# A change to a kernel

A Trainium2 kernel in raw Bass. Each change is traced through the code before it is run; then its result is given, and at the end why.

## The inputs

From the reference program:

~~~python
kernel_name = 'mk_perceiver_d2_seqx_r4_2c8ace'
~~~

The reference program's inputs, by name, type and shape:

~~~text
x: float32 [1, 128, 256]
ctx_768: float32 [1, 12544, 192]
mask_1x1xSxS2_bk0: bool [1, 1, 128, 12544]
L0_xattn_Wq: float32 [256, 256]
L0_xattn_bq: float32 [256]
L0_xattn_Wk: float32 [192, 256]
L0_xattn_bk: float32 [256]
L0_xattn_Wv: float32 [192, 256]
L0_xattn_bv: float32 [256]
L0_xattn_Wo: float32 [256, 256]
L0_xattn_bo: float32 [256]
L0_attn_Wk: float32 [64, 256]
L0_attn_Wv: float32 [64, 256]
L0_attn_Wq: float32 [64, 256]
L0_attn_Wg: float32 [1, 256]
L0_attn_bg: float32 [1]
L0_attn_Wo: float32 [256, 64]
L0_ffn_W1: float32 [1024, 256]
L0_ffn_b1: float32 [1024]
L0_ffn_W2: float32 [256, 1024]
L0_ffn_b2: float32 [256]
L1_xattn_ln_gamma: float32 [256]
L1_xattn_ln_beta: float32 [256]
L1_xattn_Wq: float32 [256, 1024]
L1_xattn_Wkv: float32 [192, 2048]
L1_xattn_Wo: float32 [1024, 256]
L1_xattn_bo: float32 [256]
L1_attn_Wq: float32 [256, 256]
L1_attn_Wk: float32 [256, 256]
L1_attn_Wv: float32 [256, 256]
L1_attn_Wo: float32 [256, 256]
L1_attn_alibi_slopes: float32 [16]
L1_attn_power: float32 [1]
L1_ffn_packed_weight: int32 [16384]
L1_ffn_weight_scale: float32 [1]
L1_ffn_bias: float32 [256]
~~~

## The kernel

This version passes the check below. Parts that the changes do not touch are left out, as marked.

~~~python
from contextlib import ExitStack
import numpy as np
import concourse.bass as bass
from concourse import mybir
F32 = mybir.dt.float32
F32R = mybir.dt.float32r
BF16 = mybir.dt.bfloat16
I32 = mybir.dt.int32
U8 = mybir.dt.uint8
ALU = mybir.AluOpType
ACT = mybir.ActivationFunctionType
AX_X = mybir.AxisListType.X
AX_XY = mybir.AxisListType.XY
P = 128
T = 128
C = 256
CKV = 192
S2 = 12544
H = 16
HQ = H * T
D0 = C // H
D1 = 64
INNER = H * D1
M0 = 64
FF = 4 * C
CH = 896
NCH = S2 // CH
TPC = CH // P
NB = CH // 2
HALVES = 2 * TPC
GROUPS = H // 2
NSUP = NCH // 2
WARM_UP = 4
TURN_WARM = 12
UNIT = 2 * P
NUNIT = S2 // UNIT
OUTER = 7
INNER_UNITS = NUNIT // OUTER
GROUP = 4
GK = GROUP * UNIT
NGROUP = 14
QUARTERS = 4
CLAMP = 10000.0
EPS_LN = 1e-5
BIG = 1.0e30
K_ID, K_TRI, K_ONE, K_DIST, K_SEL, K_HEAD = 0, 128, 256, 384, 512, 640
K_PAR = 648
K_COUNT = 650
K_HOT = 714
K_END = 745
R_BV0, R_BO0, R_B2, R_BO1, R_FB = range(5)
W_AH, W_AL, W_BH, W_BL = range(4)
X_AH, X_AL, X_B = range(3)
PAIRS = [(W_AH, X_AH), (W_AL, X_AH), (W_AH, X_AL), (W_BH, X_B), (W_BL, X_B)]
LIST = [["K0", "F", "K1", "S", "K2", "K3", "W", "m", "m", "m", "V0", "V1", "m", "m", "V2", "V3", "m", "m"]]
LIST += [["S", "m", "m", "m", "W", "m", "m"]] * 5
LIST += [["W", "R0", "R1", "V4", "V5", "V6", "R2", "R3", "L", "", "", "S"]]
UNITS = 2 * H
def steps():
    out, n, m = [], 0, 0
    for items in LIST:
        row = []
        for item in items:
            if item in ("S", "W"):
                row.append((item, 0, None))
                continue
            kind, i = item[:1], int(item[1:] or 0)
            if kind == "m":
                i, m = m, m + 1
            if kind:
                row.append((kind, i, n))
            n += 1
        out.append(row)
    return out, n
STEPS, USES = steps()
BANKS = 3
USED_BY = {n: (kind, i) for row in STEPS for kind, i, n in row if n is not None}
assert USES % BANKS == 0
def use_bank(n):
    return 5 + n % BANKS
def bank_of(kind, i):
    return use_bank(next(n for n, use in USED_BY.items() if use == (kind, i)))
def user_before(n):
    at = n - BANKS
    while at % USES not in USED_BY:
        at -= BANKS
    kind, i = USED_BY[at % USES]
    return kind, i, at < 0
# ... lines 89 to 91 left out
TURNS = ["x0", "o0", "x1", "x2", "x3", "x4", "o4", "x5"]
def turn(tag):
    return TURNS.index(tag) + 1
class Signals(dict):
# ... lines 96 to 98 left out
    def __missing__(self, name):
        self[name] = self.ctx.enter_context(self.nc.semaphore(name))
        return self[name]
def perceiver(nc, a, out):
    with ExitStack() as ctx:
        S = Signals(nc, ctx)
        def sb(name, shape, dt=F32):
            return ctx.enter_context(nc.sbuf_tensor(name, shape, dt))
        ps = ctx.enter_context(nc.psum_tensor("ps", [P, 8, 512], F32))
        raw = sb("raw", [P, 2, CH])
        ct = sb("ct", [P, 2, 3, CH], F32R)
        khl = sb("khl", [P, 2, 2, CH], F32R)
        ks = sb("ks", [P, 2 * GROUPS * CH], F32R)
        qp = sb("qp", [P, 2, 2, T], F32R)
        dm = sb("dm", [P, 2, 4, T], F32R)
# ... lines 114 to 118 left out
        pr = sb("pr", [P, 4, 1024])
# ... lines 120 to 123 left out
        wv0 = sb("wv0", [P, 4, C], F32R)
# ... lines 125 to 148 left out
        nsel = sb("nsel", [P, P], F32R)
# ... lines 150 to 155 left out
        cu2 = sb("cu2", [P, H, 2])
# ... lines 157 to 162 left out
        large = sb("large", [P, 1])
        clipf = sb("clipf", [1, 1], I32)
        cnt = sb("cnt", [P, 64])
# ... lines 166 to 169 left out
        wsum = sb("wsum", [P, 2])
# ... lines 171 to 197 left out
        fb = wraw_flat[:, 0:512].rearrange("p (h j) -> p h j", h=H)
# ... lines 199 to 208 left out
        ones = con[:, K_ONE:K_ONE + P]
        dist = con[:, K_DIST:K_DIST + P]
        headsel = con[:, K_HEAD:K_HEAD + 8]
        def bank(b, n=1):
            return ps[:, b:b + n, :].rearrange("p b n -> p (b n)")
        ctx_t = a["ctxT"]
        rows_d = nc.dram_tensor("maxima", (1, HQ), F32, kind="Internal").ap()
# ... lines 216 to 342 left out
        def _(pool):
            pool.sem_inc(S["e0_lo"], 1)
# ... lines 345 to 359 left out
            def split_lo0(c, b):
                pool.wait_ge(S["e0_hi"], c + 1)
                pool.wait_ge(S["e0_lo"], c + 1)
                nc.gpsimd.tensor_tensor(ct[:, b, X_AL, :], raw[:, 0, :], ct[:, b, X_AH, :].bitcast(F32),
                                        ALU.subtract).then_inc(S["e0_alo"], 1)
                pool.wait_ge(S["e0_alo"], c + 1)
                nc.gpsimd.tensor_tensor(ct[64:P, b, X_B, :], raw[64:P, 1, :],
                                        ct[64:P, b, X_B, :].bitcast(F32), ALU.subtract
                                        ).then_inc(S["e0_lo"], 1)
            def spread_half(c, b):
                pool.wait_ge(S["e0_chain"], 8 * c + 3)
                pool.wait_ge(S["e0_row"], 4 * c)
                carry_waits()
                nc.gpsimd.tensor_tensor(dm[:, :, :, :].rearrange("p k j q -> p (k j) q"),
                                        ident.unsqueeze(1).to_broadcast([P, 8, T]),
                                        mr[:, b, 0:8].bitcast(F32).unsqueeze(2).to_broadcast([P, 8, T]), ALU.mult
                                        ).then_inc(S["e0_dm_half"], 1)
            split_lo0(0, 0)
            pool.wait_ge(S["e0_lo"], 2)
            nc.gpsimd.memset(ks[96:P, 0:GROUPS * CH].bitcast(F32), 1.0).then_inc(S["ks_ones"], 1)
            pool.wait_ge(S["ks_ones"], 1)
            pool.wait_ge(S["qs_rows"], 192)
            spread_half(0, 0)
            pool.wait_ge(S["e0_dm_half"], 1)
            split_lo0(1, 1)
            pool.wait_ge(S["e0_lo"], 3)
# ... lines 386 to 388 left out
            while width > 1:
# ... lines 390 to 392 left out
                pool.wait_ge(S["mask_halved"], n)
            nc.gpsimd.memset(ks[96:P, GROUPS * CH:].bitcast(F32), 1.0).then_inc(S["ks_ones"], 1)
            pool.wait_ge(S["ks_ones"], 2)
            with pool.Fori(2, NCH, 2) as c:
                for b in range(2):
                    spread_half(c + b - 1, 1 - b)
                    split_lo0(c + b, b)
            spread_half(NCH - 1, 1)
            pool.wait_ge(S["e0_dm_half"], NCH)
            pool.wait_ge(S["thr"], 1)
            pool.wait_ge(S["ld_ffw"], 32)
            pool.wait_ge(S["e0_lo"], NCH + 1)
            for n in range(4):
                w, k = ffw[:, 1024 * n:1024 * n + 1024], n // 2
# ... lines 407 to 474 left out
        def _(act):
            act.sem_inc(S["e0_exp"], 2)
# ... lines 477 to 481 left out
            def xnT_copy(tag):
                transposed(tag, ps[:, 0, 0:2 * T], xnT[:, :, :].rearrange("p k t -> p (k t)"))
# ... lines 484 to 489 left out
            def split_hi0(c, b, half=None):
                if half != 1:
                    act.wait_ge(S["e0_raw"], 48 * (c + 1))
                    act.wait_ge(S["e0_vproj"], TPC * (c - 1))
                    nc.scalar.copy(ct[:, b, X_AH, :], raw[:, 0, :])
                if half != 0:
                    nc.scalar.copy(ct[:, b, X_B, :], raw[:, 1, :]).then_inc(S["e0_hi"], 1)
            def key_block_hi(c, i):
                t, n = i // 2, i % 2
                act.wait_ge(S["e0_kproj"], 4 * c + i + 1)
                nc.scalar.activation(khl[:, 0, t, n * NB:(n + 1) * NB], ps[:, bank_of("K", i), 0:NB], ACT.Identity,
                                     bias=bk0[:, t:t + 1]).then_inc(S["e0_khi"], 1)
            def value_tile(c, b, t):
                act.wait_ge(S["e0_vproj"], TPC * c + t + 1)
                nc.scalar.copy(v17_v[:, b, t, :, 0:D0],
                               ps[:, bank_of("V", t), 0:C].rearrange("p (h d) -> p h d", h=H)).then_inc(S["e0_v"], 1)
            def max_row(c, i):
                act.wait_ge(S["e0_row"], 4 * c + i + 1)
                nc.scalar.copy(qs[96:P, 512 * i:512 * i + 512], ps[96:P, bank_of("R", i), :]).then_inc(S["e0_top"], 1)
            def fall_spread(c):
                act.wait_ge(S["e0_fall"], c + 1)
                act.wait_ge(S["e0_factor"], c)
                nc.scalar.activation(fb, fall[:, :].unsqueeze(2).to_broadcast([P, H, 32]), ACT.Exp
                                     ).then_inc(S["e0_spread"], 1)
            def factor_copy(c):
                act.wait_ge(S["e0_factor"], c + 1)
                act.wait_ge(S["e0_scaled"], c)
                nc.scalar.copy(fs, ps[:, bank_of("F", 0), :]).then_inc(S["e0_factor_sb"], 1)
            act.wait_ge(S["e0_raw"], 48)
            nc.scalar.copy(ct[:, 0, X_AH, :], raw[:, 0, :])
            nc.scalar.copy(ct[:, 0, X_B, :], raw[:, 1, :]).then_inc(S["e0_hi"], 1)
            for i in range(4):
                key_block_hi(0, i)
            act.wait_ge(S["v_ones"], 2)
            for t in range(4):
                value_tile(0, 0, t)
            act.wait_ge(S["e0_raw"], 96)
            nc.scalar.copy(ct[:, 1, X_AH, :], raw[:, 0, :])
            nc.scalar.copy(ct[:, 1, X_B, :], raw[:, 1, :]).then_inc(S["e0_hi"], 1)
            for i in range(2):
                max_row(0, i)
            for t in range(4, TPC):
                value_tile(0, 0, t)
            for i in range(2, 4):
                max_row(0, i)
            fall_spread(0)
            def exponentials(c, b, t):
                for u in (2 * t, 2 * t + 1):
                    g = HALVES * c + u
                    act.wait_ge(S["e0_ok"], g + 1)
                    act.wait_ge(S["e0_score"], g + 29)
                    act.wait_ge(S["e0_pv"], g + 11)
                    nc.scalar.activation(pr[:, (HALVES * b + u) % 4, :], bank(2 * (u % 2), 2), ACT.Exp
                                         ).then_inc(S["e0_exp"], 1)
            exponentials(0, 0, 0)
            def chunk0(c, b, i2, nxt=True, split=True):
                for t in range(TPC):
                    for kind, i, n in STEPS[t]:
                        if kind == "S" and t < TPC - 1:
                            exponentials(c, b, t + 1)
                        elif kind == "F":
                            factor_copy(c)
                        elif not nxt:
                            continue
                        elif kind == "S":
                            fall_spread(c + 1)
                            exponentials(c + 1, 1 - b, 0)
                        elif kind == "K":
                            if i == 0:
                                act.wait_ge(S[f"e0_keys{b}"], 192 * (i2 + 1))
                                act.wait_ge(S["e0_head"], UNITS * (c + 1))
                            key_block_hi(c + 1, i)
                        elif kind == "V":
                            if i == 0:
                                act.wait_ge(S["e0_pv"], HALVES * (c + 1))
                            value_tile(c + 1, 1 - b, i)
                        elif kind == "R":
                            if i % 2 == 0:
                                act.wait_ge(S["e0_score"], HALVES * (c + 1) + 27 + i // 2)
                                act.wait_ge(S["e0_row_out"], 16 * (c + 1))
                            max_row(c + 1, i)
                    if split and t == 0:
                        split_hi0(c + 2, b)
# ... lines 573 to 575 left out
            chunk0(NCH - 2, 0, NSUP - 1, split=False)
            chunk0(NCH - 1, 1, NSUP - 1, nxt=False, split=False)
            act.wait_ge(S["e0_pv"], HALVES * NCH + 14)
            nc.scalar.copy(oacc[:, :, :].rearrange("p a q -> p (a q)"), ps[:, 4, :]).then_inc(S["o0_read"], 1)
            def onT_copy(tag):
                transposed(tag, ps[:, 0, 0:2 * T], onT[:, :, :].rearrange("p k t -> p (k t)"))
# ... lines 582 to 671 left out
        def _(dve):
            V = nc.vector
# ... lines 674 to 718 left out
            V.tensor_copy(nsel[:, :], con[:, K_SEL:K_SEL + P]).then_inc(S["nsel"], 1)
# ... lines 720 to 729 left out
            dve.sem_inc(S["qp"], 1)
# ... lines 731 to 734 left out
            def key_block_lo(c, i):
                t, n = i // 2, i % 2
                dve.wait_ge(S["e0_khi"], 4 * c + i + 1)
                V.scalar_tensor_tensor(khl[:, 1, t, n * NB:(n + 1) * NB], ps[:, bank_of("K", i), 0:NB],
                                       bk0[:, t:t + 1], khl[:, 0, t, n * NB:(n + 1) * NB].bitcast(F32),
                                       ALU.add, ALU.subtract).then_inc(S["e0_klo"], 1)
            def unit_max(c, m, n):
                h, half = unit_of(m)[4], unit_of(m)[3]
                if m % 16 == 0:
                    dve.wait_ge(S["e0_chain"], 8 * c)
                dve.wait_ge(S["e0_head"], UNITS * c + m + 1)
                V.tensor_reduce(cu2[:, h, half:half + 1], ps[:, use_bank(n), 0:NB], AX_X, ALU.max
                                ).then_inc(S["e0_red"], 1)
            def half_maxima(c, b, z):
                part = slice(8 * z, 8 * z + 8)
                done = 8 * c + 3 * z
                dve.wait_ge(S["e0_red"], UNITS * c + 16 * z + 16)
                V.tensor_tensor(cm[:, part], cu2[:, part, 0], cu2[:, part, 1], ALU.max).then_inc(S["e0_chain"], 1)
                dve.wait_ge(S["e0_chain"], done + 1)
                V.tensor_tensor(mx[:, part], mx[:, part], cm[:, part], ALU.max).then_inc(S["e0_chain"], 1)
                dve.wait_ge(S["e0_chain"], done + 2)
                V.tensor_scalar(mr[:, b, part], mx[:, part], CLAMP, -CLAMP, ALU.min, ALU.max
                                ).then_inc(S["e0_chain"], 1)
                if z == 0:
                    return
                dve.wait_ge(S["e0_chain"], done + 3)
                dve.wait_ge(S["e0_row"], 4 * c + 2 * z)
                V.tensor_tensor(dm[:, :, :, :].rearrange("p k j q -> p (k j) q"),
                                ident.unsqueeze(1).to_broadcast([P, 8, T]),
                                mr[:, b, part].bitcast(F32).unsqueeze(2).to_broadcast([P, 8, T]), ALU.mult
                                ).then_inc(S["e0_dm"], 1)
            def after_maxima(c, b):
                done = 8 * c + 6
                V.tensor_reduce(peak[:, :], mr[:, b, :].bitcast(F32), AX_X, ALU.max, apply_absolute_value=True
                                ).then_inc(S["e0_chain"], 1)
                dve.wait_ge(S["e0_spread"], c)
                V.tensor_tensor(fall[:, :], mr[:, 1 - b, :].bitcast(F32), mr[:, b, :].bitcast(F32), ALU.subtract
                                ).then_inc(S["e0_fall"], 1)
                dve.wait_ge(S["e0_chain"], done + 1)
                dve.wait_ge(S["e0_flag"], c)
                V.tensor_scalar(large[:, :], peak[:, :], 0.9 * CLAMP, None, ALU.is_ge).then_inc(S["e0_chain"], 1)
                dve.wait_ge(S["e0_chain"], done + 2)
                dve.sem_inc(S["e0_large"], 1)
            def clip_flag(c):
                dve.wait_ge(S["e0_flag"], c + 1)
                V.tensor_scalar(clipf[:, :], ps[0:1, bank_of("L", 0), 0:1], 0.5, None, ALU.is_gt
                                ).then_inc(S["e0_clipf"], 1)
                dve.wait_ge(S["e0_clipf"], c + 1)
                dve.sem_inc(S["carried_clip"], 1)
                return dve.value_load(clipf[0:1, 0:1], min_val=0, max_val=1)
            def prepare(c, b, t, flag):
                for kind, i, n in STEPS[t]:
                    if kind == "S" and (t < TPC - 1 or c < NCH):
                        clip(c - 1 + (t + 1) // TPC, (t + 1) % TPC, flag)
                    elif c == NCH:
                        if kind == "K" and i == 1:
                            rescale(c - 1)
                    elif kind == "K":
                        key_block_lo(c, i)
                        if i == 1 and c > 0:
                            rescale(c - 1)
                    elif kind == "m":
                        unit_max(c, i, n)
                        if i == 18:
                            half_maxima(c, b, 0)
                        if i == UNITS - 1:
                            half_maxima(c, b, 1)
                            after_maxima(c, b)
                    elif kind == "L":
                        flag = clip_flag(c)
                        with dve.If(flag < 1):
                            dve.sem_inc(S["e0_ok"], HALVES)
                            dve.sem_inc(S["clip_min"], HALVES)
                            dve.sem_inc(S["clip_max"], HALVES)
                return flag
            def rescale(c):
                dve.wait_ge(S["e0_factor_sb"], c + 1)
                dve.wait_ge(S["e0_pv"], HALVES * c + 14)
                V.tensor_tensor(ps[:, 4, :], ps[:, 4, :], fs, ALU.mult).then_inc(S["e0_scaled"], 1)
            def clip_half(c, u):
                k, z = HALVES * c + u, u % 2
                s = bank(2 * z, 2)
                if u == 0:
                    dve.wait_ge(S["e0_nm"], 16 * c + 16)
                dve.wait_ge(S["e0_score"], k + 29)
                V.scalar_tensor_tensor(s, nm[:, 1024 * z:1024 * z + 1024], CLAMP, s, ALU.add, ALU.min
                                       ).then_inc(S["clip_min"], 1)
                dve.wait_ge(S["clip_min"], k + 1)
                V.scalar_tensor_tensor(s, nm[:, 1024 * z:1024 * z + 1024], -CLAMP, s, ALU.add, ALU.max
                                       ).then_inc(S["clip_max"], 1)
                dve.wait_ge(S["clip_max"], k + 1)
                dve.sem_inc(S["e0_ok"], 1)
            def clip(c, t, flag):
                if flag is not None:
                    with dve.If(flag > 0):
                        clip_half(c, 2 * t)
                        clip_half(c, 2 * t + 1)
            flag = None
            for c in range(-1, NCH):
                for t in range(TPC):
                    flag = prepare(c + 1, (c + 1) % 2, t, flag)
                    if c == NCH - 1 and t == 0:
                        dve.wait_ge(S["ld_ffw"], 32)
                        for k in range(2):
                            V.tensor_reduce(wsum[:, k:k + 1], ffw[:, 2048 * k:2048 * k + 2048], AX_X, ALU.add,
                                            apply_absolute_value=True).then_inc(S["wsum"], 1)
                if c == 1:
                    dve.wait_ge(S["mask_halved"], 5)
                    words = mflat4[:, :].rearrange("p (u w) -> p u w", w=UNIT // 4)
                    V.tensor_reduce(cnt[:, 0:NUNIT], words[:, :, 0:2], AX_X, ALU.max).then_inc(S["mask_any"], 1)
# ... lines 845 to 1078 left out
        def _(pe):
            mm = nc.tensor.matmul
            pe.sem_inc(S["e0_score"], 28)
# ... lines 1082 to 1106 left out
            def bank_free(c, n):
                kind, i, earlier = user_before(n)
                x = c - 1 if earlier else c
                if kind == "K":
                    pe.wait_ge(S["e0_klo"], 4 * x + i + 1)
                elif kind == "F":
                    pe.wait_ge(S["e0_factor_sb"], c)
                elif kind == "m":
                    pe.wait_ge(S["e0_red"], UNITS * x + i + 1)
                elif kind == "V":
                    pe.wait_ge(S["e0_v"], TPC * x + i + 1)
                elif kind == "R":
                    pe.wait_ge(S["e0_top"], 4 * x + i + 1)
                elif kind == "L":
                    pe.wait_ge(S["e0_clipf"], x + 1)
            def project0(c, b, i, n):
                t, half = i // 2, i % 2
                if i == 0:
                    pe.wait_ge(S["e0_lo"], c + 2)
                dst = ps[:, use_bank(n), 0:NB]
                for j, (w, xx) in enumerate(PAIRS):
                    last = mm(dst, wk0[:, w, t * P:(t + 1) * P], ct[:, b, xx, half * NB:(half + 1) * NB],
                              start=(j == 0), stop=(j == 4))
                last.then_inc(S["e0_kproj"], 1)
            def values0(c, b, t, n):
                for j, (w, xx) in enumerate(PAIRS):
                    last = mm(ps[:, use_bank(n), 0:C], ct[:, b, xx, t * P:(t + 1) * P], wv0[:, w, :],
                              start=(j == 0), stop=(j == 4))
                last.then_inc(S["e0_vproj"], 1)
            def unit_scores(c, m, n):
                t, r, e, half, h = unit_of(m)
                if m % 16 == 0:
                    pe.wait_ge(S["e0_khi"], 4 * c + 2 * t + 2)
                part = slice(32 * r, 32 * r + 32)
                mm(ps[:, use_bank(n), 0:NB], qp[part, t, e, :], khl[part, 0, t, half * NB:(half + 1) * NB],
                   start=True, stop=True).then_inc(S["e0_head"], 1)
            def minus_max_row(c, i, n):
                if i // 2 == 0:
                    pe.wait_ge(S["e0_dm_half"], c + 1)
                else:
                    pe.wait_ge(S["e0_dm"], c + 1)
                mm(ps[:, use_bank(n), :], nsel[:, :], dm[:, i % 2, :, :].rearrange("p j q -> p (j q)"),
                   start=True, stop=True).then_inc(S["e0_row"], 1)
            def factors(c, n):
                pe.wait_ge(S["e0_spread"], c + 1)
                for k in range(4):
                    last = mm(ps[:, use_bank(n), k * T:(k + 1) * T], fb[:, 4 * k:4 * k + 4, :].rearrange("p h j -> p (h j)"),
                              ident, start=True, stop=True)
                last.then_inc(S["e0_factor"], 1)
            def large_sum(c, n):
                pe.wait_ge(S["e0_large"], c + 1)
                mm(ps[:, use_bank(n), 0:1], ones, large[:, :], start=True, stop=True).then_inc(S["e0_flag"], 1)
            def tile(c, b, count, t, ones=2):
                for z in range(2):
                    if t == 0:
                        pe.wait_ge(S["ks_ones"], ones)
                        pe.wait_ge(S[f"e0_keys{b}"], 192 * count)
                        pe.wait_ge(S["e0_top"], 4 * c + 2 * z + 2)
                    scores0(c, b, 2 * t + z)
            def weigh_tile(c, b, t):
                if t == 0:
                    pe.wait_ge(S["e0_scaled"], c + 1)
                for z in range(2):
                    weigh0(c, b, 2 * t + z)
            def step0(c, b, count, t, first=False, only=None):
                x, xb = c + 1, 1 - b
                for kind, i, n in STEPS[t]:
                    if kind == "S" and not first:
                        if t < TPC - 1:
                            tile(c, b, count, t + 1)
                        elif only is None:
                            tile(c + 1, 1 - b, count + b, 0)
                    elif kind == "W" and not first:
                        weigh_tile(c, b, t)
                    elif kind not in "SW":
                        prepare(x, xb, kind, i, n, first, only)
            def prepare(c, b, kind, i, n, first, only):
                if only and kind not in only or first and kind == "F":
                    return
                if not (first and n < BANKS):
                    if first and user_before(n)[0] == "F":
                        pass
                    else:
                        bank_free(c, n)
                if kind == "K":
                    project0(c, b, i, n)
                elif kind == "F":
                    factors(c - 1, n)
                elif kind == "m":
                    unit_scores(c, i, n)
                elif kind == "V":
                    values0(c, b, i, n)
                elif kind == "R":
                    minus_max_row(c, i, n)
                elif kind == "L":
                    large_sum(c, n)
            def scores0(c, b, u):
                z, t = u % 2, u // 2
                pe.wait_ge(S["e0_exp"], HALVES * c + u + 1)
                for k in range(4):
                    gg = 4 * z + k
                    last = mm(ps[:, 2 * z + k // 2, (k % 2) * 256:(k % 2) * 256 + 256],
                              ks_v[:, b, gg, t * P:(t + 1) * P], qs[:, gg * 256:gg * 256 + 256],
                              start=True, stop=True)
                last.then_inc(S["e0_score"], 1)
            def weigh0(c, b, u):
                z, t = u % 2, u // 2
                pe.wait_ge(S["e0_exp"], HALVES * c + u + 3)
                pe.wait_ge(S["e0_v"], TPC * c + t + 1)
                for k in range(8):
                    h = 8 * z + k
                    j = h % 4
                    last = mm(ps[32 * j:32 * j + 17, 4, (h // 4) * T:(h // 4 + 1) * T],
                              v17_v[:, b, t, h, :], pr[:, (HALVES * b + u) % 4, k * T:(k + 1) * T],
                              start=False, stop=True, skip_group_check=True)
                last.then_inc(S["e0_pv"], 1)
            pe.wait_ge(S["w0_lo"], 1)
            pe.wait_ge(S["qp"], 1)
            pe.wait_ge(S["zero"], 1)
            mm(ps[:, 4, :], zero[:, 0:P], zero[:, :], start=True, stop=True).then_inc(S["e0_pv"], 14)
            pe.wait_ge(S["nsel"], 1)
            for t in range(TPC):
                step0(-1, 1, None, t, first=True)
            pe.wait_ge(S["qs_rows"], 192)
            tile(0, 0, 1, 0, ones=1)
            with pe.Fori(0, (NCH - 2) // 2) as i2:
                for b in range(2):
                    for t in range(TPC):
                        step0(2 * i2 + b, b, i2 + 1, t)
            for t in range(TPC):
                step0(NCH - 2, 0, NSUP, t)
            for t in range(TPC):
                step0(NCH - 1, 1, NSUP, t, only="F")
                if t == 1:
                    pe.wait_ge(S["e0_red"], UNITS * NCH)
                    pe.wait_ge(S["e0_top"], 4 * NCH)
                    pe.wait_ge(S["e0_v"], TPC * NCH)
                    pe.wait_ge(S["e0_clipf"], NCH)
                    pe.wait_ge(S["mask_any"], 1)
                    mm(ps[0:NUNIT, 5, 4:5], cnt[:, 0:NUNIT], ones[:, 0:1], start=True, stop=True)
                    pe.wait_ge(S["wsum"], 2)
                    mm(ps[:, 5, 2:4], ones, wsum[:, :], start=True, stop=True).then_inc(S["sums_ps"], 1)
# ... lines 1249 to 1469 left out
def kernel(**inputs):
# ... lines 1471 to 1518 left out
    a = {k: nc.dram_tensor("in_" + k, v.shape, mybir.dt.from_np(v.dtype), kind="ExternalInput").ap()
         for k, v in feed.items()}
    out = nc.dram_tensor("out", (1, T, C), F32, kind="ExternalOutput").ap()
# ... lines 1522 to 1525 left out
~~~

## The check

Each version is built for the chip and then run in the instruction-level simulator with its race detector on. The run must end, and the outputs must be finite and agree with the reference within bounds. A version can fail by a data race, a semaphore race, a deadlock, NaN or inf, wrong values, a read of memory that it has not written, or a refusal by the build. The simulator fills memory that was never written with NaN and refuses most reads of bytes that still belong to an earlier tile. The race detector takes semaphore waits and drains, with what follows from them, as order. Queue order serves between TensorE's matmuls and transposes, except in the row-tile case below; on another engine it does not order a compute instruction's write after an earlier compute instruction's read, whatever the distance. It also counts as data races, when nothing orders them, two engines on one PSUM bank and 32-partition quadrant, reads included; two matmuls from different row tiles of one tiling mode into one bank and quadrant; and two Pool instructions in which different Q7 cores both read or both write the same 16 partitions, the cores being counted from each operand's start partition. A wait on an engine's compute instruction covers its earlier compute instructions. Most reads of SBUF or PSUM bytes last written under another tensor's name are refused, padding included.

## Change 1, to the kernel above

~~~diff
--- before.py
+++ after.py
@@ -52,40 +52,60 @@
 W_AH, W_AL, W_BH, W_BL = range(4)
 X_AH, X_AL, X_B = range(3)
 PAIRS = [(W_AH, X_AH), (W_AL, X_AH), (W_AH, X_AL), (W_BH, X_B), (W_BL, X_B)]
-LIST = [["K0", "F", "K1", "S", "K2", "K3", "W", "m", "m", "m", "V0", "V1", "m", "m", "V2", "V3", "m", "m"]]
-LIST += [["S", "m", "m", "m", "W", "m", "m"]] * 5
-LIST += [["W", "R0", "R1", "V4", "V5", "V6", "R2", "R3", "L", "", "", "S"]]
+ORDER = (
+    "F V V X S S W W m m m V V H H S S m m m W W m m m S S m m m W W m m m S S m m m W W m m m S S m "
+    "m m W W m m m S S m m m W W m m K K W W R R K K V V V R R L _ _ E S S "
+).split()
+EARLY_KEYS, EARLY_UNITS = 4, 0
 UNITS = 2 * H
-def steps():
-    out, n, m = [], 0, 0
-    for items in LIST:
-        row = []
-        for item in items:
-            if item in ("S", "W"):
-                row.append((item, 0, None))
-                continue
-            kind, i = item[:1], int(item[1:] or 0)
-            if kind == "m":
-                i, m = m, m + 1
-            if kind:
-                row.append((kind, i, n))
-            n += 1
-        out.append(row)
-    return out, n
-STEPS, USES = steps()
-BANKS = 3
-USED_BY = {n: (kind, i) for row in STEPS for kind, i, n in row if n is not None}
-assert USES % BANKS == 0
-def use_bank(n):
-    return 5 + n % BANKS
+def order():
+    out, seen, uses = [], dict.fromkeys("SWKVRmHFXEL", 0), 0
+    for word in ORDER:
+        kind = "m" if word[0] == "u" else word[0]
+        ring = 5 + uses % 3
+        uses += word[0] in "mKVRFL_"
+        if kind == "_":
+            continue
+        n = seen[kind]
+        seen[kind] = n + 1
+        if kind == "S":
+            later, i = divmod(n + 2, HALVES)
+            banks = (2 * (i % 2), 2 * (i % 2) + 1)
+        elif kind == "W":
+            later, i, banks = 0, n, ()
+        elif kind == "K":
+            later, i = divmod(n + EARLY_KEYS, 4)
+            later, banks = later + 1, (ring,)
+        elif kind == "m":
+            later, i = divmod(n + EARLY_UNITS, UNITS)
+            later, banks = later + 1, (int(word[1]),) if word[0] == "u" else (ring,)
+        elif kind in "FX":
+            later, i, banks = int(seen["W"] > 0), 0, (ring,) if kind == "F" else ()
+        elif kind == "H":
+            later, i, banks = 2, n, ()
+        else:
+            later, i, banks = 1, n, () if kind == "E" else (ring,)
+        out.append((kind, i, banks, later))
+    assert uses % 3 == 0
+    return out
+STEPS = order()
+USERS = {b: [at for at, step in enumerate(STEPS) if b in step[2]] for b in (0, 1, 2, 3, 5, 6, 7)}
+def done_in(c):
+    return [(at, kind, i, banks, later) for at, (kind, i, banks, later) in enumerate(STEPS)
+            if not isinstance(c, int) or 0 <= c + later < NCH]
+def user_before(c, at, b):
+    users, back = USERS[b], 0
+    k = users.index(at)
+    while not isinstance(c, int) or c - back >= -2:
+        k -= 1
+        if k < 0:
+            k, back = len(users) - 1, back + 1
+        kind, i, _, later = STEPS[users[k]]
+        if not isinstance(c, int) or 0 <= c - back + later < NCH:
+            return kind, i, later - back
+    return None
 def bank_of(kind, i):
-    return use_bank(next(n for n, use in USED_BY.items() if use == (kind, i)))
-def user_before(n):
-    at = n - BANKS
-    while at % USES not in USED_BY:
-        at -= BANKS
-    kind, i = USED_BY[at % USES]
-    return kind, i, at < 0
+    return next(banks[0] for k, n, banks, _ in STEPS if (k, n) == (kind, i))
 def unit_of(m):
     t, r, e, n = m // 16, m % 4, m // 4 % 2, m // 8 % 2
     return t, r, e, n, 8 * t + 2 * r + e
@@ -378,11 +398,11 @@
             pool.wait_ge(S["e0_lo"], 2)
             nc.gpsimd.memset(ks[96:P, 0:GROUPS * CH].bitcast(F32), 1.0).then_inc(S["ks_ones"], 1)
             pool.wait_ge(S["ks_ones"], 1)
+            split_lo0(1, 1)
+            pool.wait_ge(S["e0_lo"], 3)
             pool.wait_ge(S["qs_rows"], 192)
             spread_half(0, 0)
             pool.wait_ge(S["e0_dm_half"], 1)
-            split_lo0(1, 1)
-            pool.wait_ge(S["e0_lo"], 3)
             pool.wait_ge(S["ld_mask"], 16)
             words = mflat4[:, :].rearrange("p (u w) -> p u w", w=UNIT // 4)
             width, n = UNIT // 8, 0
@@ -395,8 +415,8 @@
             pool.wait_ge(S["ks_ones"], 2)
             with pool.Fori(2, NCH, 2) as c:
                 for b in range(2):
+                    split_lo0(c + b, b)
                     spread_half(c + b - 1, 1 - b)
-                    split_lo0(c + b, b)
             spread_half(NCH - 1, 1)
             pool.wait_ge(S["e0_dm_half"], NCH)
             pool.wait_ge(S["thr"], 1)
@@ -487,12 +507,13 @@
                 last = nc.scalar.copy(w[:, W_BH, :], wraw[:, i, 1, :])
             last.then_inc(S["w0_hi"], 1)
             xnT_copy("x0")
-            def split_hi0(c, b, half=None):
-                if half != 1:
+            def split_hi0(c, b, i):
+                if i == 0:
                     act.wait_ge(S["e0_raw"], 48 * (c + 1))
-                    act.wait_ge(S["e0_vproj"], TPC * (c - 1))
+                    if not isinstance(c, int) or c > 1:
+                        act.wait_ge(S["e0_vproj"], TPC * (c - 1))
                     nc.scalar.copy(ct[:, b, X_AH, :], raw[:, 0, :])
-                if half != 0:
+                else:
                     nc.scalar.copy(ct[:, b, X_B, :], raw[:, 1, :]).then_inc(S["e0_hi"], 1)
             def key_block_hi(c, i):
                 t, n = i // 2, i % 2
@@ -515,66 +536,47 @@
                 act.wait_ge(S["e0_factor"], c + 1)
                 act.wait_ge(S["e0_scaled"], c)
                 nc.scalar.copy(fs, ps[:, bank_of("F", 0), :]).then_inc(S["e0_factor_sb"], 1)
-            act.wait_ge(S["e0_raw"], 48)
-            nc.scalar.copy(ct[:, 0, X_AH, :], raw[:, 0, :])
-            nc.scalar.copy(ct[:, 0, X_B, :], raw[:, 1, :]).then_inc(S["e0_hi"], 1)
-            for i in range(4):
-                key_block_hi(0, i)
-            act.wait_ge(S["v_ones"], 2)
-            for t in range(4):
-                value_tile(0, 0, t)
-            act.wait_ge(S["e0_raw"], 96)
-            nc.scalar.copy(ct[:, 1, X_AH, :], raw[:, 0, :])
-            nc.scalar.copy(ct[:, 1, X_B, :], raw[:, 1, :]).then_inc(S["e0_hi"], 1)
-            for i in range(2):
-                max_row(0, i)
-            for t in range(4, TPC):
-                value_tile(0, 0, t)
-            for i in range(2, 4):
-                max_row(0, i)
-            fall_spread(0)
-            def exponentials(c, b, t):
-                for u in (2 * t, 2 * t + 1):
-                    g = HALVES * c + u
-                    act.wait_ge(S["e0_ok"], g + 1)
-                    act.wait_ge(S["e0_score"], g + 29)
-                    act.wait_ge(S["e0_pv"], g + 11)
-                    nc.scalar.activation(pr[:, (HALVES * b + u) % 4, :], bank(2 * (u % 2), 2), ACT.Exp
-                                         ).then_inc(S["e0_exp"], 1)
-            exponentials(0, 0, 0)
-            def chunk0(c, b, i2, nxt=True, split=True):
-                for t in range(TPC):
-                    for kind, i, n in STEPS[t]:
-                        if kind == "S" and t < TPC - 1:
-                            exponentials(c, b, t + 1)
-                        elif kind == "F":
-                            factor_copy(c)
-                        elif not nxt:
-                            continue
-                        elif kind == "S":
-                            fall_spread(c + 1)
-                            exponentials(c + 1, 1 - b, 0)
-                        elif kind == "K":
-                            if i == 0:
-                                act.wait_ge(S[f"e0_keys{b}"], 192 * (i2 + 1))
-                                act.wait_ge(S["e0_head"], UNITS * (c + 1))
-                            key_block_hi(c + 1, i)
-                        elif kind == "V":
-                            if i == 0:
-                                act.wait_ge(S["e0_pv"], HALVES * (c + 1))
-                            value_tile(c + 1, 1 - b, i)
-                        elif kind == "R":
-                            if i % 2 == 0:
-                                act.wait_ge(S["e0_score"], HALVES * (c + 1) + 27 + i // 2)
-                                act.wait_ge(S["e0_row_out"], 16 * (c + 1))
-                            max_row(c + 1, i)
-                    if split and t == 0:
-                        split_hi0(c + 2, b)
+            def exponentials(c, b, u):
+                g = HALVES * c + u
+                act.wait_ge(S["e0_ok"], g + 1)
+                act.wait_ge(S["e0_score"], g + 29)
+                act.wait_ge(S["e0_pv"], g + 11)
+                nc.scalar.activation(pr[:, (HALVES * b + u) % 4, :], bank(2 * (u % 2), 2), ACT.Exp
+                                     ).then_inc(S["e0_exp"], 1)
+            def chunk0(c, b, c2):
+                for at, kind, i, banks, later in done_in(c):
+                    x, xb, x2 = c + later, (b + later) % 2, c2 + (b + later) // 2
+                    if kind == "S":
+                        exponentials(x, xb, i)
+                    elif kind == "F":
+                        factor_copy(x)
+                    elif kind == "E":
+                        fall_spread(x)
+                    elif kind == "H":
+                        split_hi0(x, xb, i)
+                    elif kind == "K":
+                        if i % 2 == 0 and (not isinstance(c, int) or x > 0):
+                            act.wait_ge(S[f"e0_keys{1 - xb}"], 192 * (x2 + xb))
+                            act.wait_ge(S["e0_head"], UNITS * (x - 1) + 8 * i + 16)
+                        key_block_hi(x, i)
+                    elif kind == "V":
+                        if i == 0 and (not isinstance(c, int) or x > 0):
+                            act.wait_ge(S["e0_pv"], HALVES * x)
+                        elif i == 0:
+                            act.wait_ge(S["v_ones"], 2)
+                        value_tile(x, xb, i)
+                    elif kind == "R":
+                        if i % 2 == 0 and (not isinstance(c, int) or x > 0):
+                            act.wait_ge(S["e0_score"], HALVES * x + 27 + i // 2)
+                            act.wait_ge(S["e0_row_out"], 16 * x)
+                        max_row(x, i)
+            chunk0(-2, 0, -1)
+            chunk0(-1, 1, -1)
             with act.Fori(0, (NCH - 2) // 2) as i2:
                 for b in range(2):
                     chunk0(2 * i2 + b, b, i2)
-            chunk0(NCH - 2, 0, NSUP - 1, split=False)
-            chunk0(NCH - 1, 1, NSUP - 1, nxt=False, split=False)
+            chunk0(NCH - 2, 0, NSUP - 1)
+            chunk0(NCH - 1, 1, NSUP - 1)
             act.wait_ge(S["e0_pv"], HALVES * NCH + 14)
             nc.scalar.copy(oacc[:, :, :].rearrange("p a q -> p (a q)"), ps[:, 4, :]).then_inc(S["o0_read"], 1)
             def onT_copy(tag):
@@ -743,7 +745,7 @@
                 if m % 16 == 0:
                     dve.wait_ge(S["e0_chain"], 8 * c)
                 dve.wait_ge(S["e0_head"], UNITS * c + m + 1)
-                V.tensor_reduce(cu2[:, h, half:half + 1], ps[:, use_bank(n), 0:NB], AX_X, ALU.max
+                V.tensor_reduce(cu2[:, h, half:half + 1], ps[:, n, 0:NB], AX_X, ALU.max
                                 ).then_inc(S["e0_red"], 1)
             def half_maxima(c, b, z):
                 part = slice(8 * z, 8 * z + 8)
@@ -782,31 +784,6 @@
                 dve.wait_ge(S["e0_clipf"], c + 1)
                 dve.sem_inc(S["carried_clip"], 1)
                 return dve.value_load(clipf[0:1, 0:1], min_val=0, max_val=1)
-            def prepare(c, b, t, flag):
-                for kind, i, n in STEPS[t]:
-                    if kind == "S" and (t < TPC - 1 or c < NCH):
-                        clip(c - 1 + (t + 1) // TPC, (t + 1) % TPC, flag)
-                    elif c == NCH:
-                        if kind == "K" and i == 1:
-                            rescale(c - 1)
-                    elif kind == "K":
-                        key_block_lo(c, i)
-                        if i == 1 and c > 0:
-                            rescale(c - 1)
-                    elif kind == "m":
-                        unit_max(c, i, n)
-                        if i == 18:
-                            half_maxima(c, b, 0)
-                        if i == UNITS - 1:
-                            half_maxima(c, b, 1)
-                            after_maxima(c, b)
-                    elif kind == "L":
-                        flag = clip_flag(c)
-                        with dve.If(flag < 1):
-                            dve.sem_inc(S["e0_ok"], HALVES)
-                            dve.sem_inc(S["clip_min"], HALVES)
-                            dve.sem_inc(S["clip_max"], HALVES)
-                return flag
             def rescale(c):
                 dve.wait_ge(S["e0_factor_sb"], c + 1)
                 dve.wait_ge(S["e0_pv"], HALVES * c + 14)
@@ -824,16 +801,31 @@
                                        ).then_inc(S["clip_max"], 1)
                 dve.wait_ge(S["clip_max"], k + 1)
                 dve.sem_inc(S["e0_ok"], 1)
-            def clip(c, t, flag):
-                if flag is not None:
-                    with dve.If(flag > 0):
-                        clip_half(c, 2 * t)
-                        clip_half(c, 2 * t + 1)
             flag = None
-            for c in range(-1, NCH):
-                for t in range(TPC):
-                    flag = prepare(c + 1, (c + 1) % 2, t, flag)
-                    if c == NCH - 1 and t == 0:
+            for c in range(-2, NCH):
+                for at, kind, i, banks, later in done_in(c):
+                    ch = c + later
+                    if kind == "S":
+                        with dve.If(flag > 0):
+                            clip_half(ch, i)
+                    elif kind == "K":
+                        key_block_lo(ch, i)
+                    elif kind == "X":
+                        rescale(ch)
+                    elif kind == "m":
+                        unit_max(ch, i, banks[0])
+                        if i == 18:
+                            half_maxima(ch, ch % 2, 0)
+                        if i == UNITS - 1:
+                            half_maxima(ch, ch % 2, 1)
+                            after_maxima(ch, ch % 2)
+                    elif kind == "L":
+                        flag = clip_flag(ch)
+                        with dve.If(flag < 1):
+                            dve.sem_inc(S["e0_ok"], HALVES)
+                            dve.sem_inc(S["clip_min"], HALVES)
+                            dve.sem_inc(S["clip_max"], HALVES)
+                    if c == NCH - 1 and (kind, i) == ("S", 3):
                         dve.wait_ge(S["ld_ffw"], 32)
                         for k in range(2):
                             V.tensor_reduce(wsum[:, k:k + 1], ffw[:, 2048 * k:2048 * k + 2048], AX_X, ALU.add,
@@ -1104,33 +1096,42 @@
                     mm(dst, wq0[:, k, t * P:(t + 1) * P], xnT[:, k, :], start=(k == 0), stop=False)
                 last = mm(dst, wq0[0:1, 2, t * P:(t + 1) * P], ones[0:1, :], start=False, stop=True)
             last.then_inc(S["qs_ps"], 1)
-            def bank_free(c, n):
-                kind, i, earlier = user_before(n)
-                x = c - 1 if earlier else c
-                if kind == "K":
-                    pe.wait_ge(S["e0_klo"], 4 * x + i + 1)
-                elif kind == "F":
-                    pe.wait_ge(S["e0_factor_sb"], c)
-                elif kind == "m":
-                    pe.wait_ge(S["e0_red"], UNITS * x + i + 1)
-                elif kind == "V":
-                    pe.wait_ge(S["e0_v"], TPC * x + i + 1)
-                elif kind == "R":
-                    pe.wait_ge(S["e0_top"], 4 * x + i + 1)
-                elif kind == "L":
-                    pe.wait_ge(S["e0_clipf"], x + 1)
+            def bank_free(c, at, banks):
+                waited = []
+                for b in banks:
+                    user = user_before(c, at, b)
+                    if user is None or user in waited:
+                        continue
+                    waited.append(user)
+                    kind, i, later = user
+                    x = c + later
+                    if kind == "S":
+                        pe.wait_ge(S["e0_exp"], HALVES * x + i + 3)
+                    elif kind == "K":
+                        pe.wait_ge(S["e0_klo"], 4 * x + i + 1)
+                    elif kind == "F":
+                        assert later >= 0
+                        pe.wait_ge(S["e0_factor_sb"], x + 1)
+                    elif kind == "m":
+                        pe.wait_ge(S["e0_red"], UNITS * x + i + 1)
+                    elif kind == "V":
+                        pe.wait_ge(S["e0_v"], TPC * x + i + 1)
+                    elif kind == "R":
+                        pe.wait_ge(S["e0_top"], 4 * x + i + 1)
+                    elif kind == "L":
+                        pe.wait_ge(S["e0_clipf"], x + 1)
             def project0(c, b, i, n):
                 t, half = i // 2, i % 2
                 if i == 0:
                     pe.wait_ge(S["e0_lo"], c + 2)
-                dst = ps[:, use_bank(n), 0:NB]
+                dst = ps[:, n, 0:NB]
                 for j, (w, xx) in enumerate(PAIRS):
                     last = mm(dst, wk0[:, w, t * P:(t + 1) * P], ct[:, b, xx, half * NB:(half + 1) * NB],
                               start=(j == 0), stop=(j == 4))
                 last.then_inc(S["e0_kproj"], 1)
             def values0(c, b, t, n):
                 for j, (w, xx) in enumerate(PAIRS):
-                    last = mm(ps[:, use_bank(n), 0:C], ct[:, b, xx, t * P:(t + 1) * P], wv0[:, w, :],
+                    last = mm(ps[:, n, 0:C], ct[:, b, xx, t * P:(t + 1) * P], wv0[:, w, :],
                               start=(j == 0), stop=(j == 4))
                 last.then_inc(S["e0_vproj"], 1)
             def unit_scores(c, m, n):
@@ -1138,71 +1139,26 @@
                 if m % 16 == 0:
                     pe.wait_ge(S["e0_khi"], 4 * c + 2 * t + 2)
                 part = slice(32 * r, 32 * r + 32)
-                mm(ps[:, use_bank(n), 0:NB], qp[part, t, e, :], khl[part, 0, t, half * NB:(half + 1) * NB],
+                mm(ps[:, n, 0:NB], qp[part, t, e, :], khl[part, 0, t, half * NB:(half + 1) * NB],
                    start=True, stop=True).then_inc(S["e0_head"], 1)
             def minus_max_row(c, i, n):
                 if i // 2 == 0:
                     pe.wait_ge(S["e0_dm_half"], c + 1)
                 else:
                     pe.wait_ge(S["e0_dm"], c + 1)
-                mm(ps[:, use_bank(n), :], nsel[:, :], dm[:, i % 2, :, :].rearrange("p j q -> p (j q)"),
+                mm(ps[:, n, :], nsel[:, :], dm[:, i % 2, :, :].rearrange("p j q -> p (j q)"),
                    start=True, stop=True).then_inc(S["e0_row"], 1)
             def factors(c, n):
                 pe.wait_ge(S["e0_spread"], c + 1)
                 for k in range(4):
-                    last = mm(ps[:, use_bank(n), k * T:(k + 1) * T], fb[:, 4 * k:4 * k + 4, :].rearrange("p h j -> p (h j)"),
+                    last = mm(ps[:, n, k * T:(k + 1) * T], fb[:, 4 * k:4 * k + 4, :].rearrange("p h j -> p (h j)"),
                               ident, start=True, stop=True)
                 last.then_inc(S["e0_factor"], 1)
             def large_sum(c, n):
                 pe.wait_ge(S["e0_large"], c + 1)
-                mm(ps[:, use_bank(n), 0:1], ones, large[:, :], start=True, stop=True).then_inc(S["e0_flag"], 1)
-            def tile(c, b, count, t, ones=2):
-                for z in range(2):
-                    if t == 0:
-                        pe.wait_ge(S["ks_ones"], ones)
-                        pe.wait_ge(S[f"e0_keys{b}"], 192 * count)
-                        pe.wait_ge(S["e0_top"], 4 * c + 2 * z + 2)
-                    scores0(c, b, 2 * t + z)
-            def weigh_tile(c, b, t):
-                if t == 0:
-                    pe.wait_ge(S["e0_scaled"], c + 1)
-                for z in range(2):
-                    weigh0(c, b, 2 * t + z)
-            def step0(c, b, count, t, first=False, only=None):
-                x, xb = c + 1, 1 - b
-                for kind, i, n in STEPS[t]:
-                    if kind == "S" and not first:
-                        if t < TPC - 1:
-                            tile(c, b, count, t + 1)
-                        elif only is None:
-                            tile(c + 1, 1 - b, count + b, 0)
-                    elif kind == "W" and not first:
-                        weigh_tile(c, b, t)
-                    elif kind not in "SW":
-                        prepare(x, xb, kind, i, n, first, only)
-            def prepare(c, b, kind, i, n, first, only):
-                if only and kind not in only or first and kind == "F":
-                    return
-                if not (first and n < BANKS):
-                    if first and user_before(n)[0] == "F":
-                        pass
-                    else:
-                        bank_free(c, n)
-                if kind == "K":
-                    project0(c, b, i, n)
-                elif kind == "F":
-                    factors(c - 1, n)
-                elif kind == "m":
-                    unit_scores(c, i, n)
-                elif kind == "V":
-                    values0(c, b, i, n)
-                elif kind == "R":
-                    minus_max_row(c, i, n)
-                elif kind == "L":
-                    large_sum(c, n)
+                mm(ps[:, n, 0:1], ones, large[:, :], start=True, stop=True).then_inc(S["e0_flag"], 1)
             def scores0(c, b, u):
                 z, t = u % 2, u // 2
-                pe.wait_ge(S["e0_exp"], HALVES * c + u + 1)
                 for k in range(4):
                     gg = 4 * z + k
                     last = mm(ps[:, 2 * z + k // 2, (k % 2) * 256:(k % 2) * 256 + 256],
@@ -1225,27 +1181,51 @@
             pe.wait_ge(S["zero"], 1)
             mm(ps[:, 4, :], zero[:, 0:P], zero[:, :], start=True, stop=True).then_inc(S["e0_pv"], 14)
             pe.wait_ge(S["nsel"], 1)
-            for t in range(TPC):
-                step0(-1, 1, None, t, first=True)
-            pe.wait_ge(S["qs_rows"], 192)
-            tile(0, 0, 1, 0, ones=1)
+            def chunk0(c, b, c2):
+                for at, kind, i, banks, later in done_in(c):
+                    x, xb, x2 = c + later, (b + later) % 2, c2 + (b + later) // 2
+                    bank_free(c, at, banks)
+                    if kind == "S":
+                        if i < 2:
+                            first = isinstance(c, int) and x == 0
+                            if first:
+                                pe.wait_ge(S["qs_rows"], 192)
+                            pe.wait_ge(S["ks_ones"], 1 if first else 2)
+                            pe.wait_ge(S[f"e0_keys{xb}"], 192 * (x2 + 1))
+                            pe.wait_ge(S["e0_top"], 4 * x + 2 * i + 2)
+                        scores0(x, xb, i)
+                    elif kind == "W":
+                        if i == 0:
+                            pe.wait_ge(S["e0_scaled"], x + 1)
+                        weigh0(x, xb, i)
+                    elif kind == "K":
+                        project0(x, xb, i, banks[0])
+                    elif kind == "F":
+                        factors(x, banks[0])
+                    elif kind == "m":
+                        unit_scores(x, i, banks[0])
+                    elif kind == "V":
+                        values0(x, xb, i, banks[0])
+                    elif kind == "R":
+                        minus_max_row(x, i, banks[0])
+                    elif kind == "L":
+                        large_sum(x, banks[0])
+                    if isinstance(c, int) and c == NCH - 1 and (kind, i) == ("W", 3):
+                        pe.wait_ge(S["e0_red"], UNITS * NCH)
+                        pe.wait_ge(S["e0_top"], 4 * NCH)
+                        pe.wait_ge(S["e0_v"], TPC * NCH)
+                        pe.wait_ge(S["e0_clipf"], NCH)
+                        pe.wait_ge(S["mask_any"], 1)
+                        mm(ps[0:NUNIT, 5, 4:5], cnt[:, 0:NUNIT], ones[:, 0:1], start=True, stop=True)
+                        pe.wait_ge(S["wsum"], 2)
+                        mm(ps[:, 5, 2:4], ones, wsum[:, :], start=True, stop=True).then_inc(S["sums_ps"], 1)
+            chunk0(-2, 0, -1)
+            chunk0(-1, 1, -1)
             with pe.Fori(0, (NCH - 2) // 2) as i2:
                 for b in range(2):
-                    for t in range(TPC):
-                        step0(2 * i2 + b, b, i2 + 1, t)
-            for t in range(TPC):
-                step0(NCH - 2, 0, NSUP, t)
-            for t in range(TPC):
-                step0(NCH - 1, 1, NSUP, t, only="F")
-                if t == 1:
-                    pe.wait_ge(S["e0_red"], UNITS * NCH)
-                    pe.wait_ge(S["e0_top"], 4 * NCH)
-                    pe.wait_ge(S["e0_v"], TPC * NCH)
-                    pe.wait_ge(S["e0_clipf"], NCH)
-                    pe.wait_ge(S["mask_any"], 1)
-                    mm(ps[0:NUNIT, 5, 4:5], cnt[:, 0:NUNIT], ones[:, 0:1], start=True, stop=True)
-                    pe.wait_ge(S["wsum"], 2)
-                    mm(ps[:, 5, 2:4], ones, wsum[:, :], start=True, stop=True).then_inc(S["sums_ps"], 1)
+                    chunk0(2 * i2 + b, b, i2)
+            chunk0(NCH - 2, 0, NSUP - 1)
+            chunk0(NCH - 1, 1, NSUP - 1)
             pe.wait_ge(S["thr"], 1)
             mm(ps[0:NUNIT, 7, 256:257], tri[0:NUNIT, 0:NUNIT], kept[0:NUNIT, 0:1], start=True, stop=True)
             mm(ps[0:1, 7, 258:259], kept[0:NUNIT, 0:1], ones[0:NUNIT, 0:1], start=True, stop=True
~~~

### Trace

1. The diff, hunk by hunk.
- `LIST`/`steps` become `ORDER`/`order()`, with per-item banks and a `later` chunk offset. `user_before` now takes `(c, at, b)`. This touches PSUM banks 0-3 and 5-7.
- Pool: `split_lo0` moves before `spread_half` (`ct`, `dm`, `e0_lo`, `e0_dm_half`).
- ACT: `split_hi0` is split into two H items, and `chunk0` is rebuilt from the list (`khl`, `v17`, `qs`, `pr`, `fb`, `fs`).
- DVE: `prepare` and `clip` are replaced by one loop over `range(-2, NCH)` (`cu2`, `mr`, `dm`, `large`, `e0_klo`, `e0_chain`, `e0_row`).
- PE: `bank_free`, `chunk0`, and the final sums after `("W", 3)`. `scores0` loses its own `e0_exp` wait.

2. Counting `ORDER`. S occurs 14 times, W 14, m 3+27+2 = 32, V 7, K 4, R 4, H 2, and F, X, L, E once each, with two `_`. Bank uses are 32+7+4+4+1+1+2 = 51, and 51 % 3 = 0, so the assert holds.
Offsets: K gives `divmod(n + 4, 4)` = (1, n), then `later + 1` = 2, so K belongs to chunk c+2. The m, V, R, L and E items are c+1. H is c+2. F, X and W are c. S covers i = 2..13 of c, then i = 0, 1 of c+1.

3. Ring slots. F 0, V0 1, V1 2, m0-m2 3-5, V2 6, V3 7, m3-m31 8-36, K0 37, K1 38, R0 39, R1 40, K2 41, K3 42, V4-V6 43-45, R2 46, R3 47, L 48. Banks are 5 + slot % 3: m31 on 5, K0 on 6, K1 on 7, R0 on 5, R1 on 6.

4. Does dropping `pe.wait_ge(S["e0_exp"], HALVES * c + u + 1)` lose a wait? For S with i = u, the earlier user of banks 0-1 or 2-3 is i = u-2, and `bank_free` waits `HALVES * x + i + 3` = 14c+u+1. For i = 0 the earlier user is i = 12 of the previous chunk: 14c+15 = 14(c+1)+1. These equal the removed values. At x = 0 `user_before` gives None, where the old threshold of 1 was already met by `act.sem_inc(S["e0_exp"], 2)`. Nothing is lost.

5. Is the `khl` reuse wait on ACT right? For x = 1: xb = 1, x2 = 0, so it waits `e0_keys0` >= 192, the keys of chunk 0. For x = 2: xb = 0, x2 = 1, so `e0_keys1` >= 192. `e0_head` is 32(x-1)+16 for i = 0 and +32 for i = 2, covering the units of each t. The DMA side (`stack_keys`) is left out. The printed thresholds are consistent.

6. `ct` reuse. H(2) waits `e0_vproj` >= 7, all V of chunk 0, which the PE issues in chunk -1. H(0) and H(1) have no prior reader in this loop. Pool's `split_lo0(2)` needs `e0_hi` >= 3, and H(2) is in ACT's chunk 0. Placing it before `spread_half(1)`, which needs `e0_chain` >= 11, is consistent because H precedes m18 in the list.

7. First trip, c = -2. Only items with later = 2 remain: H(0), then K0-K3(0). The PE waits `e0_lo` >= 2 and projects to banks 6, 7, 7, 5. K2 on bank 7 waits for K1: `e0_klo` >= 2. DVE has nothing else in this trip, so it supplies it. `e0_klo` ends at 4.

8. Second trip, c = -1. On DVE the surviving items, in order, are m0..m31 of chunk 0, then K0(1), K1(1), K2(1), K3(1), then L(0), then S(0). At m31:
`if i == UNITS - 1: half_maxima(ch, ch % 2, 1)`.
Inside, after the three chain operations, stands `dve.wait_ge(S["e0_row"], 4 * c + 2 * z)` with c = 0, z = 1, which is `e0_row` >= 2. This protects `dm`, which Pool filled through `spread_half(0, 0)` and which R0 and R1 read. The wait is unconditional.

9. Who raises `e0_row` to 2? In the printed code only `minus_max_row` increments it, one per R item, and `max_row` waits `4 * c + i + 1`, so the count has no preset. R0(0) and R1(0) must both complete. PE order in this trip after m31(0) is K0(1), K1(1), (W filtered), R0(0), R1(0).
- K0 on bank 6 is preceded by slot 34, m29, and K1 on bank 7 by slot 35, m30. Both reductions are done before DVE's wait.
- R0 on bank 5 is preceded by slot 36, m31: `e0_red` >= 32. `unit_max` for m31 comes before `half_maxima`, so this is satisfied, and `e0_dm_half` >= 1 comes from Pool. `e0_row` becomes 1.
- R1 on bank 6: slot 40 - 3 = 37, K0.

10. Is that K0 kept by the filter? `user_before(-1, at, 6)` finds K0 with later = 2, and 0 <= -1+2 < 14, so it returns ("K", 0, 2). `bank_free` then issues `pe.wait_ge(S["e0_klo"], 4 * x + i + 1)` with x = 1: `e0_klo` >= 5. The value is 4 from step 7.

11. Who supplies the fifth `e0_klo`? Only `key_block_lo(1, 0)` on DVE, which in DVE's stream stands after m31(0) and so after the blocked `half_maxima(0, 0, 1)`. The cycle is therefore:
- DVE waits for `e0_row` 2, which needs R1(0) on the PE.
- The PE waits before R1(0) for `e0_klo` 5, which needs DVE's K0(1).
Each engine runs its own stream in order at a wait, and neither can pass. ACT's `key_block_hi(1, 0)` may finish but does not increment `e0_klo`.

12. Did the old order have this edge? There, R0 and R1 followed the last m with no K between them, and K came at the start of the next row list, after the maxima. DVE's `e0_row` wait then depended, on DVE's side, only on instructions it had already issued. Moving K K ahead of R R made the new edge. A middle trip repeats it: `e0_row` >= 4(c+1)+2 against `e0_klo` >= 4(c+2)+1.

13. Remaining places. `flag` is set by L before the first S on DVE at c = -1, so `flag > 0` never sees None. In the last trips, c = 12 drops K and H, and c = 13 keeps only F, X, S and W. F(13) on bank 5 waits for L(13). The sums after W3 use bank 5 only after the red, top, v and clipf waits. None of these fails before the stop.

14. Weighing. The cycle of steps 8-11 is certain on every schedule. It occurs in chunk -1, before any S item of chunk 0, and does not depend on data. No race was found in the items ahead of it. The forecast is that the kernel hangs, with PE at R1 and DVE at the `dm` wait.

Verdict before the run: it deadlocks (chance of passing: 3 in 100).

### Result

The version deadlocked.

~~~text
DeadlockException: Deadlock detected!
simulate(): machine quiescent with 9 timeline(s) still parked — deadlock:
  Core 0: PE waits for DVE, DVE waits for PE.
  The program has branches, so an instruction said to be still to come may never run.
  Core 0: PE is stuck at I-6450 (EventSemaphore, just before kernel.py:1149): e0_klo (Sem113) is 4 and must be >= 5. DVE I-2064 (TensorScalarPtr, kernel.py:740) would add 1, but comes 6 instructions after I-2054, where DVE is stuck; 51 more instructions would add to it.
  Core 0: DVE is stuck at I-2054 (TensorTensor, kernel.py:764): e0_row (Sem150) is 1 and must be >= 2. PE I-6451 (Matmult, kernel.py:1149) would add 1, but comes 1 instruction after I-6450, where PE is stuck; 14 more instructions would add to it.
  Core 0: SP is stuck at I-117 (EventSemaphore, just before kernel.py:280): e0_top (Sem116) is 1 and must be >= 4. ACT I-1052 (TensorCopy, kernel.py:529) would add 1, but ACT is stuck at it; 14 more instructions would add to it.
  Core 0: ACT is stuck at I-1052 (TensorCopy, kernel.py:529): e0_row (Sem150) is 1 and must be >= 2. PE I-6451 (Matmult, kernel.py:1149) would add 1, but comes 1 instruction after I-6450, where PE is stuck; 14 more instructions would add to it.
  Core 0: PL is stuck at I-767 (EventSemaphore, just before kernel.py:383): e0_hi (Sem146) is 2 and must be >= 3. ACT I-1142 (Te
~~~

## Trying a fix

Step 11 found this cycle: the PE's e0_klo (4, needs 5) precedes R1(0), while DVE's e0_row (1, needs 2) precedes K0(1). ACT and SP wait behind it; the Pool entry is cut off. R1 must take a bank whose reader DVE has already passed.

~~~diff
--- before.py
+++ after.py
@@ -55,5 +55,5 @@
 ORDER = (
     "F V V X S S W W m m m V V H H S S m m m W W m m m S S m m m W W m m m S S m m m W W m m m S S m "
-    "m m W W m m m S S m m m W W m m K K W W R R K K V V V R R L _ _ E S S "
+    "m m W W m m m S S m m m W W m m K W W R R K K K V V V R R L _ _ E S S "
 ).split()
 EARLY_KEYS, EARLY_UNITS = 4, 0
~~~

K0 keeps slot 37; R0 and R1 take 38 and 39, behind m30 and m31, whose reductions precede DVE's wait. K1 then waits for K0, after that wait; K2 and K3 wait for R0 and R1. The 51 bank uses remain, and the filters still find earlier users when K is dropped. New waits on e0_top follow ACT's list order. The left-out SP order and faults hidden behind the first chunk remain the risk. Chance of passing: 80 in 100.

The patched version failed with a data race.

~~~text
RaceCondition: Serialization hazard (Pool instruction with Q7 core 0 reading SBUF partitions 64-79 then Pool instruction with Q7 core 4 reading SBUF partitions 64-79): the earlier instruction is Pool instruction #24 and engine Pool is only synchronized with Pool instructions through #23 when the current instruction issues; two Q7 cores both reading, or both writing, the same 16 SBUF partitions at the same time can corrupt data and hang the Pool engine (seen on trn2 hardware). Make the Pool engine wait for the earlier instruction's completion before it issues the current one.
Earlier instruction:
I-770 :  PL TensorTensor wait:S[e0_alo]>=R[Pool_tmp_764] out=[dt.float32r@ct_set+345856:[[5376, 64], [1, 896]]] in=[dt.float32@raw_set+115584:[[1792, 64], [1, 896]], dt.float32@ct_set+345856:[[5376, 64], [1, 896]]] op=AluOpType.subtract  update:S[e0_lo]++1
Current instruction:
[cut]
~~~

### A second try, on top of the first

The first cause held: its deadlock is gone, and another fault that it hid now shows. `split_lo0` ends with a `tensor_tensor` on `64:P`, I-770, whose core 0 reads partitions 64-79. The current instruction is cut off, but the next compute in the loop is `spread_half`'s, from partition 0, where core 4 reads 64-79. The old loop reached `spread_half(c, 0)` only after `e0_chain` 8c+3; those maxima need K of chunk c, and the PE had waited `e0_lo` c+2 for it. The swapped lines run `spread_half(c + b - 1, 1 - b)` behind `split_lo0(c + b, b)`, and that chain covers only the previous split. A wait for the new split's own count is missing. The prologue's `pool.wait_ge(S["e0_lo"], 3)` supplies it there; only the loop needs mending, without undoing the swap.

~~~diff
--- before.py
+++ after.py
@@ -417,4 +417,5 @@
                 for b in range(2):
                     split_lo0(c + b, b)
+                    pool.wait_ge(S["e0_lo"], c + b + 2)
                     spread_half(c + b - 1, 1 - b)
             spread_half(NCH - 1, 1)
~~~

`e0_lo` is preset to 1 and gains one per split, so it is c+b+2 exactly when split c+b has completed. Pool raises it before the wait, so no cycle arises. In the other direction, the next split's second instruction waits for `e0_alo`, which covers the spread. The last split reaches 15, the same as the later NCH + 1 wait. What remains is a fault in the middle or last trips, or in left-out parts. Chance of passing: 80 in 100.

The patched version passed the check.

The first try's run tested the edit to `ORDER` alone: the deadlock ended and the race showed. The wait was not tested alone. Together they pass, though not run on a chip, and cure both faults. K1's place ahead of `R R` and the overlap of the split's last subtraction with the next spread are given up. The first cause says "R1 must take a bank": DVE could instead reach its `e0_row` wait after `key_block_lo` for K0.

## Why change 1 failed

An in-order stream must not wait for an increment that stands behind another engine's wait for something later in that same stream. This follows from the code; a chip would hang as well, since these are real semaphore waits. The old list kept keys out from between the last `m` and R1.

By the check's rule, two Pool instructions need a completion wait or an explicit drain between them where different Q7 cores, counted from each operand's start partition, both read or both write the same 16 partitions. The old order implied one through the same chunk's maxima.

The trace in hindsight. The forecast of a deadlock was right, and steps 8 to 11 decided it. The counts they use hold: 51 ring uses, m31 in slot 36, K0 in slot 37, R1 in slot 40. Step 9 inferred that `e0_row` has no preset although lines are left out; the run bears that out. Step 5 rested in part on the unseen `stack_keys`.

Step 6 tested only waits. It called the move of `split_lo0` before `spread_half` consistent, without asking which Q7 cores read the same partitions in the two. Step 14's search for races looked only at the items ahead of the hang, and the race lies in Pool's loop, which the hang held at its first wait, on `e0_hi`. The first try's run showed it, and the patched version, with the wait on `e0_lo`, passed.

To carry over. When a PE order list is rearranged over a rotating bank ring, recompute each item's previous bank user and check that the engine freeing that bank does not first wait for the item itself or for a later one of the PE. When two Pool calls are swapped, check also which wait kept their Q7 cores apart.
